# A change to a kernel

A Trainium2 kernel in raw Bass. Each change is traced through the code before it is run; then its result is given, and at the end why.

## The inputs

From the reference program:

~~~python
kernel_name = 'mk_decoder_preln_d1_seqx_r8_14d6cb'
~~~

The reference program's inputs, by name, type and shape:

~~~text
x: float32 [8, 128, 256]
ctx_2048: float32 [8, 128, 256]
L0_attn_W_dq: float32 [256, 128]
L0_attn_W_uq: float32 [128, 224]
L0_attn_W_qr: float32 [128, 32]
L0_attn_W_dkv: float32 [256, 170]
L0_attn_W_ukv: float32 [170, 480]
L0_attn_W_kr: float32 [256, 32]
L0_attn_W_o: float32 [256, 256]
L0_attn_q_ln_w: float32 [128]
L0_attn_q_ln_b: float32 [128]
L0_attn_kv_ln_w: float32 [170]
L0_attn_kv_ln_b: float32 [170]
L0_xattn_Wh: float32 [2, 128, 128]
L0_xattn_wg_w: float32 [256, 256]
L0_xattn_wo_w: float32 [256, 256]
L0_xattn_gn_gamma: float32 [256]
L0_xattn_gn_beta: float32 [256]
L0_ffn_gate_w: float32 [16, 256]
L0_ffn_w_gate_up: float32 [16, 256, 352]
L0_ffn_w_down: float32 [16, 176, 256]
L0_ffn_shared_gate_up: float32 [256, 704]
L0_ffn_shared_down: float32 [352, 256]
~~~

## The kernel

This version passes the check below. Parts that the changes do not touch are left out, as marked.

~~~python
import numpy as np
import concourse.bass as bass
from concourse import mybir
from contextlib import ExitStack
T = 128
B = 8
D = 256
KD = D // 128
H, DH = 16, 16
HN = 14
NOPE = HN * DH
ROPE = (H - HN) * DH
QP = D // 2
KP = 2 * D // 3
KPH = KP // 2
MW = QP + KP + 2 * ROPE
QW = D + ROPE
CH = 4
NC = H // CH
# ... lines 20 to 22 left out
I = 176
# ... lines 24 to 28 left out
LN_EPS, GN_EPS = 1e-5, 1e-3
# ... lines 30 to 35 left out
C_ID, C_ROPE, C_HEAD, C_DECAY = 0, 128, 128 + 4 * DH, 128 + 4 * DH + 8
# ... lines 37 to 73 left out
def decoder_layer(nc, x, x_t, ctx_in, table, table_b, table_r, w_m, w_q, w_kv, w_out, ln_q, ln_kv, wh, wh_t, wg, wo, gn,
# ... lines 75 to 78 left out
    with ctx:
        def sb(name, shape, dt=f32):
            return ctx.enter_context(nc.sbuf_tensor(name, shape, dt))
        def sem(name):
            return ctx.enter_context(nc.semaphore(name))
        ffn_in = nc.dram_tensor("ffn_in", [B * T, D], f32).ap()
        expert_out = nc.dram_tensor("expert_out", [DUMMY + BLOCKS * T, D], f32).ap()
        tab = sb("tab", [128, C_N])
        wm_s = sb("wm_s", [128, KD, MW])
        idf = tab[:, C_ID:C_ID + 128]
        tabr = wm_s[:].rearrange("p k n -> p (k n)")[:, 0:R_N]
# ... lines 90 to 96 stand in the diff
        lnq_s = sb("lnq_s", [128, 2])
        lnkv_s = sb("lnkv_s", [KPH, 2, 2])
        wh_s = sb("wh_s", [128, XH, HD])
        wg_s = sb("wg_s", [128, KD, D])
        wo_s = sb("wo_s", [128, KD, D])
        gn_s = sb("gn_s", [128, KD, 2])
        gate_s = sb("gate_s", [128, KD, 32])
        gu_s = sb("gu_s", [128, KD, E, 2 * I])
        dn_s = sb("dn_s", [IH, 2, E, D])
        sgu_s = sb("sgu_s", [128, KD, 2 * SI])
        x_s = sb("x_s", [128, B, D])
# ... lines 108 to 115 left out
        lat = sb("lat", [128, 2, QP + KP])
        cqT = sb("cqT", [128, 2, T])
        ckvT = sb("ckvT", [KPH, 2, 2, T])
        qk = sb("qk", [128, 2, 2 * D])
# ... lines 120 to 124 left out
        prT = sb("prT", [128, PR, CH, T])
        rden = sb("rden", [128, 2, H])
        den = sb("den", [128, 2, H])
        oT = sb("oT", [128, 2, KD, T])
        xb = sb("xb", [128, 2, D])
        bxT = sb("bxT", [128, 2, KD, T])
        cT = qx_s[:].rearrange("p b k t -> p (b k t)")[:, 0:B * D].rearrange("p (h b t) -> p h b t", h=XH, b=B)
        wht_s, whm_s = bxT[:, 0], bxT[:, 1]
        xTr = gu_s[:, 1, E // 2:, :].rearrange("p e n -> p (e n)")[:, 0:KD * B * T].rearrange(
            "p (k b t) -> p k b t", k=KD, b=B)
# ... lines 135 to 140 stand in the diff
        agp = sb("agp", [128, 2, 2, 2, 2])
# ... lines 142 to 149 stand in the diff
        NX = 3
        XPARTS = [(0, 1), (1, 2), (2, 8)]
        ld_x = [sem(f"ld_x{i}") for i in range(NX)]
        (ld_table, ld_table_b, ld_w_m, ld_w_q, ld_w_kv, ld_ln, ld_w_out, ld_ctx0, ld_ctx1, ld_wh, ld_wh_t,
         ld_wg_wo, ld_gate, ld_shared, ld_gate_up, ld_down) = [sem(n) for n in (
            "ld_table ld_table_b ld_w_m ld_w_q ld_w_kv ld_ln ld_w_out ld_ctx0 ld_ctx1 ld_wh ld_wh_t ld_wg_wo ld_gate "
            "ld_shared ld_gate_up ld_down").split()]
        ld_table_r, ld_identity, ld_x_t = sem("ld_table_r"), sem("ld_identity"), [sem(f"ld_x_t{i}") for i in range(2)]
        ld_decay = sem("ld_decay")
        pe_w_mean, dve_centred, dve_latents = sem("pe_w_mean"), sem("dve_centred"), sem("dve_latents")
        dve_block_hot, act_block_numbers, pool_block_numbers = sem("dve_block_hot"), sem("act_block_numbers"), sem("pool_block_numbers")
        set_ones, set_pool, set_mean = sem("set_ones"), sem("set_pool"), sem("set_mean")
        (pe_latents, pe_latents_T, pe_keys_values, pe_queries, pe_qk_T, pe_scores, pe_probs_T,
         pe_weighed, pe_rden_T, pe_attn_out, pe_x1_T, pe_cross_scores) = [sem(n) for n in (
            "pe_latents pe_latents_T pe_keys_values pe_queries pe_qk_T pe_scores pe_probs_T pe_weighed "
            "pe_rden_T pe_attn_out pe_x1_T pe_cross_scores").split()]
        pe_gates, dve_gates, act_last_gates = sem("pe_gates"), sem("dve_gates"), sem("act_last_gates")
        pe_wh_square, pe_ctx_keys, pe_ctx_values = sem("pe_wh_square"), sem("pe_ctx_keys"), sem("pe_ctx_values")
        chain = sem("chain")
        (dve_x_var, dve_queries, dve_qk_T, dve_row_max, dve_x1, dve_x1_var,
         dve_x1_normed, dve_latents_var, dve_latents_normed, dve_attn_normed, dve_rden) = [sem(n) for n in (
            "dve_x_var dve_queries dve_qk_T dve_row_max dve_x1 dve_x1_var dve_x1_normed "
            "dve_latents_var dve_latents_normed dve_attn_normed dve_rden").split()]
        (act_exp, act_keys_values, act_rden_T, act_probs_T, act_x1_T,
# ... lines 174 to 181 stand in the diff
            "dve_decayed pe_mix dve_mix_var pool_mix_rstd dve_mix_normed pe_mix_T act_mix_T pool_gated "
            "pe_cross_out dve_x2_var pool_x2_rstd dve_ffn_in pe_ffn_in_T act_ffn_in_T pe_logits").split()]
        pe_logits_T, act_logits_T = sem("pe_logits_T"), sem("act_logits_T")
        dve_x2, pe_shared_up = sem("dve_x2"), sem("pe_shared_up")
        (dve_logits, act_router_exp, dve_top2, pe_counts, dve_block_experts) = [sem(n) for n in (
            "dve_logits act_router_exp dve_top2 pe_counts dve_block_experts").split()]
        dve_slot_hot, pe_slot_table, dve_rows, dma_ffn_in = [sem(n) for n in "dve_slot_hot pe_slot_table dve_rows dma_ffn_in".split()]
        act_shared_silu, dve_shared_hidden, pe_shared_down, dve_shared_added = [sem(n) for n in (
            "act_shared_silu dve_shared_hidden pe_shared_down dve_shared_added").split()]
        dma_gathered = [sem(f"dma_gathered{i}") for i in range(RB)]
        dma_scattered = [sem(f"dma_scattered{i}") for i in range(RB)]
        (pe_block_T, dve_block_T, pe_expert_up, act_expert_silu, dve_hidden, pe_hidden_T, act_hidden_T,
         pe_expert_down, act_expert_out) = [sem(n) for n in (
            "pe_block_T dve_block_T pe_expert_up act_expert_silu dve_hidden pe_hidden_T act_hidden_T "
            "pe_expert_down act_expert_out").split()]
        dma_token_outputs = [sem(f"dma_token_outputs{i}") for i in range(B)]
        dve_ring = sem("dve_ring")
        dve_first_sum, dve_second_sum, dma_out = sem("dve_first_sum"), sem("dve_second_sum"), sem("dma_out")
# ... lines 200 to 202 left out
            return flat[:, at:at + cols]
        prr = [pr_s[:].rearrange("p r h t -> p (r h t)"), 0]
        ptr = [prT[:].rearrange("p r h t -> p (r h t)"), 0]
        qtr = [qkT[:].rearrange("p r h t -> p (r h t)"), 0]
        qkr = [qk[:].rearrange("p r t -> p (r t)"), 0]
        aT, atmp = sb("aT", [128, XH, T])[:], sb("atmp", [128, XH, T])[:]
        yh = [xh, xb]
        yT = [xT, bxT]
        zT = [oT, prr[0][:, 0:KD * 2 * T].rearrange("p (k b t) -> p k b t", k=KD, b=2)]
        mix_bank = [0, 6, 7, 1]
# ... lines 213 to 219 stand in the diff
        ffn_bank = lambda q: bank[4 if q < PAIRS - 1 else 2]
        xfT = ck_s
        lgx = carve(qtr, B * E + B)
        lg, second_gap = lgx[:, 0:B * E].rearrange("p (t e) -> p t e", t=B), lgx[:, B * E:]
        exx = carve(qtr, B * E + B)
        ex, second_exp = exx[:, 0:B * E].rearrange("p (t e) -> p t e", t=B), exx[:, B * E:]
        rest = carve(qtr, B * E).rearrange("p (t e) -> p t e", t=B)
        s8 = sb("s8", [128, 8, B])
        oh = carve(qtr, 2 * B * E).rearrange("p (k t e) -> p k t e", k=2, t=B)
        lgT = carve(qtr, 2 * B * E)
# ... lines 230 to 263 left out
        def xpart(b):
            return [i for i, (lo, hi) in enumerate(XPARTS) if lo <= b < hi][0]
        block = ctx.enter_context(nc.Block())
        @block.sync
        def _(sp):
            xv = x.rearrange("b p d -> p b d")
            sp.dma_start(wm_s[:], w_m.rearrange("(k p) n -> p k n", p=128)).then_inc(ld_w_m, 16)
            sp.dma_start(x_s[:, 0:1, :], xv[:, 0:1, :]).then_inc(ld_x[0], 16)
# ... lines 272 to 274 left out
            sp.dma_start(x_s[:, 1:2, :], xv[:, 1:2, :]).then_inc(ld_x[1], 16)
# ... lines 276 to 278 left out
            sp.dma_start(x_s[:, 2:8, :], xv[:, 2:8, :]).then_inc(ld_x[2], 16)
# ... lines 280 to 313 left out
            for t in range(B - 2):
                sp.wait_ge(dve_second_sum, t + 1)
                sp.dma_start(out[t, :, :], x_s[:, t, :]).then_inc(dma_out, 16)
            sp.wait_ge(dve_shared_added, PAIRS)
            sp.dma_start(out[B - 2, :, :], x_s[:, B - 2, :]).then_inc(dma_out, 16)
            for r in range(RB):
                sp.wait_ge(dma_scattered[r], 16 * len(range(r, BLOCKS, RB)))
            sp.wait_ge(dma_out, 16 * B)
        @block.gpsimd
        def _(pool):
            nc.gpsimd.memset(halfpow[:], -0.5).then_inc(set_pool, 1)
            nc.gpsimd.memset(v_s[:], 0.0).then_inc(set_pool, 1)
            pool.wait_ge(set_pool, 2)
            def rsqrt(kind, b, ready, done):
                pool.wait_ge(ready, b + 1)
                nc.gpsimd.tensor_tensor(rs[:, kind, b % 2, :], ve[:, kind, b % 2, :], halfpow[:, 0:1],
# ... lines 330 to 336 stand in the diff
                    pool.wait_ge(pe_rden_T, b)
# ... lines 338 to 345 stand in the diff
                if tiles(i + 2):
                    rsqrt_latent(i + 2)
                if tiles(i - 1):
                    rsqrt(LX1, i - 1, dve_x1_var, pool_x1_rstd)
            spread_rden(B - 1)
            rsqrt(LX1, B - 1, dve_x1_var, pool_x1_rstd)
            def rsqrt_pair(kind, q, ready, done):
                pool.wait_ge(ready, q + 1)
                nc.gpsimd.tensor_tensor(rsp[:, kind, q % 2, :], vep[:, kind, q % 2, :], halfpow[:, 0:2], ALU.pow).then_inc(done, 1)
            def gate_mix(q):
# ... lines 356 to 375 left out
            for k in range(2):
                last = nc.gpsimd.tensor_tensor(num_b[:, 0, k * B:(k + 1) * B, :], num[:, k * B:(k + 1) * B, :],
                                               tabr[:, R_TOK:R_TOK + B].unsqueeze(2).to_broadcast([128, B, BLOCKS]), ALU.mult)
# ... lines 379 to 394 left out
        def _(pe):
            mm, tr = nc.tensor.matmul, nc.tensor.transpose
            def front_project(b):
                pe.wait_ge(ld_x_t[0 if b < 2 else 1], 16)
                if b >= 2:
                    pe.wait_ge(dve_queries, b)
                for k in range(KD):
                    if b == 0:
                        pe.wait_ge(dve_centred, k + 1)
                    last = mm(latent_bank(b)[:, 0:MW], xTr[:, k, b, :], wm_s[:, k, :], start=k == 0, stop=k == KD - 1)
                last.then_inc(pe_latents, 1)
            def weight_mean():
                pe.wait_ge(set_mean, 1)
                pe.wait_ge(ld_w_m, 16)
                for k in range(KD):
                    last = mm(bank[2][:, 0:MW], mean_w[:], wm_s[:, k, :], start=k == 0, stop=k == KD - 1)
                last.then_inc(pe_w_mean, 1)
            def latent_transpose(b):
                pe.wait_ge(dve_latents_normed, b + 1)
                tr(latent_bank(b)[:, 0:T], lat[:, b % 2, 0:QP], idf)
                for k in range(2):
                    last = tr(latent_bank(b)[0:KPH, (k + 1) * T:(k + 2) * T],
# ... lines 417 to 435 stand in the diff
                pe.wait_ge(act_keys_values, b + 1)
                if b == 1:
                    pe.wait_ge(act_ctx_keys, 4)
                if b == 2:
                    pe.wait_ge(act_ctx_values, 4)
                for k in range(4):
                    last = tr(qk_bank(b)[:, k * T:(k + 1) * T], qk[:, b % 2, k * 128:(k + 1) * 128], idf)
                last.then_inc(pe_qk_T, 1)
# ... lines 444 to 449 stand in the diff
                pe.wait_ge(dve_qk_T, b + 1)
                for g in range(2):
                    for r in range(NC):
                        rows = slice(32 * r, 32 * r + 32)
                        last = mm(score_bank(r)[:, g * 2 * T:(g + 1) * 2 * T].rearrange("p (h k) -> p h k", h=2),
                                  qkT[rows, b % 2, g, :], kbd[rows, b % 2, g, :, :], start=False, stop=g == 1,
                                  skip_group_check=True)
                last.then_inc(pe_scores, 1)
            def prob_transpose(n):
# ... lines 459 to 461 left out
                for h in range(CH):
                    last = tr(bank[2][:, h * T:(h + 1) * T], pr_s[:, n % 2, h, :], idf)
                last.then_inc(pe_probs_T, 1)
            def weigh_values(n):
                b, c = n // NC, n % NC
# ... lines 467 to 470 left out
                for h in range(CH):
                    v0 = (4 * half + h) * 2 * DH
                    v0 = VB - DH + v0 if par else v0
                    last = mm(bank[6][2 * DH * h:2 * DH * (h + 1), half * T:(half + 1) * T],
                              v_s[:, b % 3].rearrange("p a n -> p (a n)")[:, v0:v0 + 2 * DH], prT[:, n % PR, h, :],
                              start=c == 0, stop=c == NC - 1, skip_group_check=True)
# ... lines 477 to 479 left out
            def rden_transpose(b):
                pe.wait_ge(pool_rden_spread, b + 1)
                for k in range(KD):
                    last = mm(bank[6][:, (KD + k) * T:(KD + k + 1) * T], rdx[:, k * T:(k + 1) * T], idf,
                              start=False, stop=False, is_transpose=True, skip_group_check=True)
                last.then_inc(pe_rden_T, 1)
            def out_project(b):
                pe.wait_ge(dve_attn_normed, b + 1)
                pe.wait_ge(dve_qk_T, min(b + 3, B))
                if b == B - 2:
                    pe.wait_ge(act_x1_T, b)
                if b == B - 1:
                    pe.wait_ge(act_exp, NC * B - 2)
                for k in range(KD):
                    last = mm(out_bank(b)[:, 0:D], oT[:, b % 2, k, :], wout_s[:, k, :], start=k == 0, stop=k == KD - 1)
# ... lines 495 to 508 stand in the diff
                if b == 0:
                    pe.wait_ge(act_exp, NC * B - 3)
                for h in range(XH):
                    last = mm(bank[7][:, h * T:(h + 1) * T], ck_s[:, h, b, :], qx_s[:, b, XH + h, :],
                              start=b == 0 and h == 0, stop=b == B - 1, skip_group_check=True)
                last.then_inc(pe_cross_scores, 1)
            def wh_square():
                pe.wait_ge(ld_wh_t, 16)
                for h in range(XH):
# ... lines 518 to 526 left out
            def ctx_values(g, j):
                if g == 0:
                    pe.wait_ge(ld_wh, 16)
                    pe.wait_ge(act_ctx_keys, j + 1)
                else:
                    pe.wait_ge(act_keys_values, 3) if j else pe.wait_ge(dve_qk_T, 2)
                for u in range(2):
                    for h in range(XH):
                        last = mm(ctx_value_bank(g, j)[:, u * D + h * HD:u * D + (h + 1) * HD],
                                  cT[:, h, 4 * g + 2 * j + u, :], wh_s[:, h, :], start=True, stop=True)
                last.then_inc(pe_ctx_values, 1)
            def gates(q, m):
                if m == 0:
                    pe.wait_ge(act_x1_T, 2 * q + 2)
# ... lines 541 to 546 left out
            tiles = lambda b: 0 <= b < B
            pe.wait_ge(set_mean, 1)
            for k in range(7):
                mm(bank[7][:, 0:T], mean_w[:], mean_w[:], start=True, stop=True)
            weight_mean()
            wh_square()
            front_project(0)
            front_project(1)
            ctx_keys(0, 0)
            pe.wait_ge(ld_identity, 16)
            latent_transpose(0)
# ... lines 558 to 598 stand in the diff
                if tiles(i - 1):
                    pe.wait_ge(act_rden_T, i)
                    weigh_values(n - 2)
                    weigh_values(n - 1)
                if i == B - 1:
                    gates(2, 0)
                    gates(2, 1)
                if tiles(i + 1):
                    qk_transpose(i + 1)
# ... lines 608 to 631 stand in the diff
            rden_transpose(B - 1)
            cross_transpose(B - 2)
            cross_scores(0)
            cross_scores(1)
            out_project(B - 1)
            for b in range(2, B - 1):
                cross_scores(b)
            cross_transpose(B - 1)
            cross_scores(B - 1)
            gates(3, 0)
# ... lines 642 to 648 left out
            def mix_transpose(q):
# ... lines 650 to 652 left out
                for b in range(2):
                    for k in range(KD):
                        last = tr(bank[2][:, (2 * k + b) * T:(2 * k + b + 1) * T],
                                  yh[q % 2][:, b, k * 128:(k + 1) * 128], idf)
# ... lines 657 to 666 left out
            def ffn_transpose(q):
# ... lines 668 to 670 left out
                elif q:
                    pe.wait_ge(act_ffn_in_T, q)
                for b in range(2):
                    for k in range(KD):
                        last = tr(ffn_bank(q)[:, (2 * k + b) * T:(2 * k + b + 1) * T],
                                  x1_s[:, 2 * q + b, k * 128:(k + 1) * 128], idf)
# ... lines 677 to 685 left out
            def logits_transpose():
                pe.wait_ge(act_logits_T, 1)
                for b in range(2):
                    last = tr(bank[5][:, (2 + b) * T:(3 + b) * T], lgT[:, b * T:(b + 1) * T], idf)
                last.then_inc(pe_logits, 1)
            def shared_up(q, c, halves=(0, 1)):
# ... lines 692 to 695 left out
                elif q:
# ... lines 697 to 714 left out
            def count_pairs():
# ... lines 716 to 718 left out
                for t in range(B - 1):
                    mm(rank[:, (t + 1) * E:].rearrange("p (t e) -> p t e", e=E), onesb[:],
                       mb[:, t:t + 1, :].to_broadcast([128, B - 1 - t, E]), start=t == 0, stop=False,
# ... lines 722 to 736 left out
            def block_transpose(i):
# ... lines 738 to 741 left out
                for k in range(KD):
                    last = tr(bank[6 + i % 2][:, k * T:(k + 1) * T], bx[:, slot, k * 128:(k + 1) * 128], idf)
                last.then_inc(pe_block_T, 1)
            def hidden_transpose(i):
# ... lines 746 to 750 left out
                for k in range(2):
                    last = tr(hidden_bank(i)[0:IH, k * T:(k + 1) * T], bh[:, i % 2, k * IH:(k + 1) * IH], idf)
# ... lines 753 to 851 left out
        def _(act):
            copy = lambda o, i: nc.scalar.activation(o, i, ACT.Copy)
            def exps(n):
                act.wait_ge(dve_row_max, n + 1)
                if n >= 2:
                    act.wait_ge(pe_probs_T, n - 1)
                if n >= 2 * NC and n % NC == 0:
                    act.wait_ge(dve_rden, n // NC - 1)
                for h in range(CH):
                    d0 = n % NC // 2 * 8 + 2 * h + n % 2
                    last = nc.scalar.activation(pr_s[:, n % 2, h, :], score_bank(n)[:, h * T:(h + 1) * T], ACT.Exp,
                                                bias=mx[:, n % 4, h:h + 1], accum_out=den[:, n // NC % 2, d0:d0 + 1])
                last.then_inc(act_exp, 1)
            def kv_out(b):
                act.wait_ge(pe_keys_values, b + 1)
                if b >= 2:
                    act.wait_ge(pe_qk_T, b - 1)
                if b >= 3:
                    act.wait_ge(pe_weighed, NC * (b - 2))
                copy(qk[:, b % 2, D:D + NOPE], bank[3][:, 0:NOPE])
                copy(v_s[:, b % 3, :, 0:VB - DH].rearrange("p a (h e) -> p a h e", h=8)[:, :, :, 0:DH],
                     bank[3][:, NOPE:NOPE + D].rearrange("p (a h d) -> p a h d", a=2, h=8)).then_inc(act_keys_values, 1)
            def rdT_out(b):
                act.wait_ge(pe_rden_T, b + 1)
                if b >= 1:
                    act.wait_ge(dve_attn_normed, b)
                copy(rdT, bank[6][:, KD * T:2 * KD * T]).then_inc(act_rden_T, 1)
            def prT_out(n):
                act.wait_ge(pe_probs_T, n + 1)
                if n >= PR:
                    act.wait_ge(pe_weighed, n - PR + 1)
                copy(prT[:, n % PR, :, :].rearrange("p k t -> p (k t)"), bank[2][:]).then_inc(act_probs_T, 1)
# ... lines 884 to 890 stand in the diff
                                     ACT.Relu).then_inc(act_last_gates, 1)
            def latents_out(b):
                act.wait_ge(pe_latents_T, b + 1)
                nc.scalar.activation(cqT[:, b % 2, :], latent_bank(b)[:, 0:T], ACT.Identity, scale=lnq_s[:, 0:1], bias=lnq_s[:, 1:2])
                for k in range(2):
                    last = nc.scalar.activation(ckvT[:, b % 2, k, :], latent_bank(b)[0:KPH, (k + 1) * T:(k + 2) * T],
                                                ACT.Identity, scale=lnkv_s[:, k, 0:1], bias=lnkv_s[:, k, 1:2])
                last.then_inc(act_latents, 1)
            def wh_square_out():
                act.wait_ge(pe_wh_square, 1)
# ... lines 901 to 908 left out
            tiles = lambda b: 0 <= b < B
# ... lines 910 to 914 left out
            act.dma_start(wq_s[:], w_q).then_inc(ld_w_q, 16)
            wh_square_out()
            ctx_keys_out(0, 0)
            act.wait_ge(ld_ln, 32)
            latents_out(0)
            ctx_keys_out(0, 1)
            kv_out(0)
            latents_out(1)
            ctx_values_out(0, 0)
# ... lines 924 to 950 stand in the diff
            prT_out(NC * B - 1)
            rdT_out(B - 1)
            x1T_out(B - 2)
            x1T_out(B - 1)
            def yT_out(q):
                act.wait_ge(pe_mix_T, q + 1)
                if q >= 2:
                    act.wait_ge(pool_gated, q - 1)
                for k in range(KD):
# ... lines 960 to 1030 left out
            act.dma_start(out[B - 1, :, :], x_s[:, B - 1, :]).then_inc(dma_out, 16)
        @block.vector
        def _(dve):
            V = nc.vector
            count = [0]
            def link(ins):
                count[0] += 1
                ins.then_inc(chain, 1)
                dve.wait_ge(chain, count[0])
            def variance(kind, b, src, eps, done):
                link(V.bn_stats(st[:, 0, :], src))
                link(V.bn_aggr(ag[:, kind, b % 2, :], st[:, 0, :]))
                V.tensor_scalar_add(ve[:, kind, b % 2, :], ag[:, kind, b % 2, 1:2], eps).then_inc(done, 1)
            def normalize(kind, b, o, src):
                return V.tensor_scalar(o, src, ag[:, kind, b % 2, 0:1], rs[:, kind, b % 2, :], ALU.subtract, ALU.mult)
            def x_variance(b):
# ... lines 1047 to 1053 stand in the diff
                    dve.wait_ge(act_exp, n - 3)
                V.tensor_reduce(mx[:, n % 4, :], score_bank(n)[:].rearrange("p (h k) -> p h k", h=CH), op=ALU.max,
                                axis=AX.X, negate=True).then_inc(dve_row_max, 1)
            def qk_out(b):
                dve.wait_ge(pe_qk_T, b + 1)
                if b >= 2:
                    dve.wait_ge(pe_scores, b - 1)
                V.tensor_copy(qkT[:, b % 2, 0:2, :], qk_bank(b)[:, 0:2 * T].rearrange("p (g t) -> p g t", g=2))
                for g in range(2):
                    last = V.tensor_tensor(kbd[:, b % 2, g, :, :],
                                           qk_bank(b)[:, (2 + g) * T:(3 + g) * T].unsqueeze(1).to_broadcast([128, 2, T]),
                                           tab[:, C_HEAD:C_HEAD + 2].unsqueeze(2).to_broadcast([128, 2, T]), ALU.mult)
                last.then_inc(dve_qk_T, 1)
            def rope(which, src, dst, done, scale=None):
                t = rope_t[:, which, :]
                cs = tab[:, C_ROPE:C_ROPE + 2 * ROPE]
                if scale is None:
                    link(V.tensor_tensor(t, src, cs, ALU.mult))
                else:
                    link(V.scalar_tensor_tensor(t, src, scale, cs, ALU.mult, ALU.mult))
                V.tensor_tensor(dst, t[:, 0:ROPE], t[:, ROPE:2 * ROPE], ALU.add).then_inc(done, 1)
            def q_out(b):
                dve.wait_ge(pe_queries, b + 1)
                if b >= 2:
                    dve.wait_ge(pe_qk_T, b - 1)
                link(V.tensor_copy(qk[:, b % 2, 0:NOPE], latent_bank(b)[:, 0:NOPE]))
                rope(0, latent_bank(b)[:, NOPE:NOPE + 2 * ROPE], qk[:, b % 2, NOPE:D], dve_queries)
            def latent_variance(b):
                dve.wait_ge(pe_latents, b + 1)
                V.bn_stats(st[:, 0, :], latent_bank(b)[:, 0:QP])
# ... lines 1084 to 1091 stand in the diff
                    dve.wait_ge(pe_latents_T, b - 1)
                    dve.wait_ge(pe_qk_T, b - 1)
                dve.wait_ge(pool_latents_rstd, b + 1)
# ... lines 1095 to 1104 stand in the diff
                                           lnkv_s[:, k, 0:1], lnkv_s[:, k, 1:2], ALU.mult, ALU.add)
                last.then_inc(dve_latents, 1)
            def centre_weights():
                dve.wait_ge(pe_w_mean, 1)
                for k in range(KD):
                    V.tensor_tensor(wm_s[:, k, :], wm_s[:, k, :], bank[2][:, 0:MW], ALU.subtract).then_inc(dve_centred, 1)
            def denominators(b):
                dve.wait_ge(act_exp, NC * (b + 1))
                if b >= 2:
                    dve.wait_ge(pool_rden_spread, b - 1)
# ... lines 1115 to 1119 left out
            def out_normalize(b):
                dve.wait_ge(pe_weighed, NC * (b + 1))
# ... lines 1122 to 1125 left out
            def residual_attention(b):
                dve.wait_ge(pe_attn_out, b + 1)
                V.tensor_tensor(x1_s[:, b, :], bank[3 if b < B - 1 else 0][:, 0:D], x_s[:, b, :], ALU.add).then_inc(dve_x1, 1)
            def x1_variance(b):
                dve.wait_ge(dve_x1, b + 1)
                variance(LX1, b, x1_s[:, b, :], LN_EPS, dve_x1_var)
            def x1_normalize(b):
                dve.wait_ge(pool_x1_rstd, b + 1)
                if b >= 2:
                    dve.wait_ge(pe_x1_T, b - 1)
                normalize(LX1, b, xb[:, b % 2, :], x1_s[:, b, :]).then_inc(dve_x1_normed, 1)
            V.memset(onesb[:], 1.0).then_inc(set_ones, 1)
            V.memset(mean_w[:], 1.0 / D).then_inc(set_mean, 1)
            x_variance(0)
            centre_weights()
            latent_variance(0)
            dve.wait_ge(ld_table, 16)
            latent_normalize(0)
            x_variance(1)
            latent_variance(1)
# ... lines 1146 to 1159 stand in the diff
                if tiles(i + 2):
                    latent_variance(i + 2)
                if i >= B - 2:
                    gates_out(i - (B - 2))
                if tiles(i - 1):
                    out_normalize(i - 1)
                if i == B - 1:
                    gates_out(2)
                if tiles(i + 1):
                    qk_out(i + 1)
                if tiles(i + 2):
# ... lines 1171 to 1183 stand in the diff
            x1_variance(B - 1)
            x1_normalize(B - 1)
            dve.wait_ge(pe_cross_scores, B)
            dve.wait_ge(ld_decay, 16)
            link(V.tensor_tensor(atmp, bank[7][:, 0:XH * T].rearrange("p (h t) -> p h t", h=XH),
                                 tab[:, C_DECAY:C_DECAY + XH * T].rearrange("p (h t) -> p h t", h=XH), ALU.mult))
            link(V.scalar_tensor_tensor(aT, atmp, -1.0, atmp, ALU.mult, ALU.max))
            V.tensor_scalar_max(aT, aT, 1.0).then_inc(dve_decayed, 1)
            def variance_pair(kind, q, src, eps, done):
                V.bn_stats(st[:, 0, :], src[:, 0, :])
                link(V.bn_stats(st[:, 1, :], src[:, 1, :]))
                V.bn_aggr(agp[:, kind, q % 2, 0, :], st[:, 0, :])
                link(V.bn_aggr(agp[:, kind, q % 2, 1, :], st[:, 1, :]))
# ... lines 1197 to 1213 left out
            def ffn_variance(q):
                dve.wait_ge(pe_cross_out, q + 1)
                V.tensor_tensor(x_s[:, 2 * q:2 * q + 2, :].rearrange("p b d -> p (b d)"), bank[cross_bank[q % 2]][:],
# ... lines 1217 to 1220 left out
                variance_pair(FFN, q, x_s[:, 2 * q:2 * q + 2, :], LN_EPS, dve_x2_var)
            def ffn_normalize(q):
                dve.wait_ge(pool_x2_rstd, q + 1)
                normalize_pair(FFN, q, x1_s[:, 2 * q:2 * q + 2, :], x_s[:, 2 * q:2 * q + 2, :]).then_inc(dve_ffn_in, 1)
# ... lines 1225 to 1231 left out
            def shared_add(q):
                dve.wait_ge(pe_shared_down, q + 1)
                pair = x_s[:, 2 * q:2 * q + 2, :].rearrange("p b d -> p (b d)")
# ... lines 1235 to 1251 left out
            iota = tab[:, C_IOTA:C_IOTA + E].unsqueeze(1).to_broadcast([128, B, E])
            wide = lambda s: s.unsqueeze(2).to_broadcast([128, B, E])
# ... lines 1254 to 1281 left out
            link(V.tensor_tensor(c, bank[2][:, B * E:(B + 1) * E].unsqueeze(2).to_broadcast([128, E, B]),
                                 tabr[:, R_THR:R_THR + B].unsqueeze(1).to_broadcast([128, E, B]), ALU.is_gt))
            link(V.reduce_sum(nb[:, 0, :], c, AX.X))
            link(V.tensor_tensor(cmp, nb[:, 0, :].unsqueeze(1).to_broadcast([128, E, E]),
# ... lines 1286 to 1289 left out
            link(V.tensor_tensor(t128[:, 0], bank[2][:, 0:B * E].rearrange("p (t e) -> p t e", e=E),
                                 nb[:, 2, :].unsqueeze(1).to_broadcast([128, B, E]), ALU.add))
            link(V.tensor_tensor(ohp, t128[:, 0:1].to_broadcast([128, 2, B, E]), oh, ALU.mult))
# ... lines 1293 to 1297 left out
            V.tensor_tensor(num, tabr[:, R_BLK:R_BLK + BLOCKS].unsqueeze(1).to_broadcast([128, 2 * B, BLOCKS]),
                                 posf[:, 2, :].unsqueeze(2).to_broadcast([128, 2 * B, BLOCKS]), ALU.is_equal).then_inc(dve_block_hot, 1)
            V.tensor_tensor(hot, tabr[:, R_SLOT:R_SLOT + T].unsqueeze(1).to_broadcast([128, 2 * B, T]),
                            posf[:, 1, :].unsqueeze(2).to_broadcast([128, 2 * B, T]), ALU.is_equal).then_inc(dve_slot_hot, 1)
# ... lines 1302 to 1317 left out
            link(V.tensor_tensor(bcmp, nb[0:1, 1, :].unsqueeze(1).to_broadcast([1, BLOCKS, E]),
                                 tabr[0:1, R_BLK:R_BLK + BLOCKS].unsqueeze(2).to_broadcast([1, BLOCKS, E]), ALU.is_le))
# ... lines 1320 to 1336 left out
            def weigh_pair(t):
                dve.wait_ge(dve_shared_added, min(t // 2 + 1, PAIRS - 1))
                for k in range(2):
                    for u in (t, t + 1):
                        dve.wait_ge(dve_first_sum, u + 1) if k else dve.wait_ge(dma_token_outputs[u], 16)
                        V.scalar_tensor_tensor(x_s[:, u, :], yg[u][:, k, :], top_w[k][:, u:u + 1], x_s[:, u, :],
# ... lines 1343 to 1363 left out
            for b in range(2):
# ... lines 1365 to 1367 left out
                V.tensor_tensor(x_s[:, t, :], last_pair_out(b), x_s[:, t, :], ALU.add).then_inc(dve_shared_added, 1)
def kernel(**inputs):
# ... lines 1370 to 1380 left out
    arrays = {
# ... lines 1382 to 1389 left out
        "w_kv": _np.concatenate([g[a + "W_ukv"][:, :NOPE],
                                 by_quadrant(g[a + "W_ukv"][:, NOPE:]).transpose(0, 3, 2, 1, 4, 5).reshape(KP, D)], 1),
# ... lines 1392 to 1415 left out
~~~

## The check

Each version is built for the chip and then run in the instruction-level simulator with its race detector on. The run must end, and the outputs must be finite and agree with the reference within bounds. A version can fail by a data race, a semaphore race, a deadlock, NaN or inf, wrong values, a read of memory that it has not written, or a refusal by the build. The simulator fills memory that was never written with NaN and refuses most reads of bytes that still belong to an earlier tile. The race detector takes semaphore waits and drains, with what follows from them, as order. Queue order serves between TensorE's matmuls and transposes, except in the row-tile case below; on another engine it does not order a compute instruction's write after an earlier compute instruction's read, whatever the distance. It also counts as data races, when nothing orders them, two engines on one PSUM bank and 32-partition quadrant, reads included; two matmuls from different row tiles of one tiling mode into one bank and quadrant; and two Pool instructions in which different Q7 cores both read or both write the same 16 partitions, the cores being counted from each operand's start partition. A wait on an engine's compute instruction covers its earlier compute instructions. Most reads of SBUF or PSUM bytes last written under another tensor's name are refused, padding included.

## Change 1, to the kernel above

~~~diff
--- before.py
+++ after.py
@@ -90,7 +90,7 @@
         tabb = sb("tabb", [128, 3 * 128], bf16)
         maskb, trib, idb = (tabb[:, i * 128:(i + 1) * 128] for i in range(3))
         onesb = sb("onesb", [128, 128], bf16)
-        halfpow = sb("halfpow", [128, 3])
+        halfpow = sb("halfpow", [128, B])
         wq_s = sb("wq_s", [128, QW])
         wkv_s = sb("wkv_s", [KPH, 2, NOPE + D])
         wout_s = sb("wout_s", [128, KD, D])
@@ -135,6 +135,7 @@
         rdx = bxT[:, 1].rearrange("p k t -> p (k t)")
         rdT = bxT[:, 0].rearrange("p k t -> p (k t)")
         st = sb("st", [128, 2, 6])
+        stx, agx = sb("stx", [128, B, 6]), sb("agx", [128, B, 2])
         ag = sb("ag", [128, 2, 2, 2])
         ve = sb("ve", [128, 2, 2, 1])
         rs = sb("rs", [128, 2, 2, 1])
@@ -142,8 +143,10 @@
         vep = sb("vep", [128, 2, 2, 2])
         rsp = sb("rsp", [128, 2, 2, 2])
         ag2 = sb("ag2", [128, 2, 2, 2])
-        ve2 = sb("ve2", [128, 2, 3])
-        rs2 = sb("rs2", [128, 2, 3])
+        vex = sb("vex", [128, B])
+        rsx = sb("rsx", [128, B])
+        ve2 = sb("ve2", [128, 2, 2])
+        rs2 = sb("rs2", [128, 2, 2])
         LX, LX1 = range(2)
         MIX, FFN = range(2)
         bank = [ctx.enter_context(nc.psum_tensor(f"bank{i}", [128, 512], f32)) for i in range(8)]
@@ -174,8 +177,8 @@
          act_latents, act_wh_square, act_ctx_keys, act_ctx_values) = [sem(n) for n in (
             "act_exp act_keys_values act_rden_T act_probs_T act_x1_T "
             "act_latents act_wh_square act_ctx_keys act_ctx_values").split()]
-        (pool_latents_rstd, pool_x1_rstd, pool_rden_spread) = [sem(n) for n in (
-            "pool_latents_rstd pool_x1_rstd pool_rden_spread").split()]
+        (pool_latents_rstd, pool_x_rstd, pool_x1_rstd, pool_rden_spread) = [sem(n) for n in (
+            "pool_latents_rstd pool_x_rstd pool_x1_rstd pool_rden_spread").split()]
         (dve_decayed, pe_mix, dve_mix_var, pool_mix_rstd, dve_mix_normed, pe_mix_T, act_mix_T,
          pool_gated, pe_cross_out, dve_x2_var, pool_x2_rstd, dve_ffn_in, pe_ffn_in_T, act_ffn_in_T,
          pe_logits) = [sem(n) for n in (
@@ -213,7 +216,7 @@
         latent_bank = lambda b: bank[6 if b == 1 else 4]
         score_bank = lambda n: bank[(7, 0, 1, 5)[n % NC]]
         qk_bank = lambda b: bank[3 if b else 5]
-        x1T_bank = lambda b: bank[4 if b < B - 4 else 3 if b < B - 1 else 0]
+        x1T_out_bank = lambda b: bank[3][:, D:2 * D] if b < B - 1 else bank[0][:, 0:D]
         ctx_key_bank = lambda g, h: bank[(6, 3)[h] if g else h]
         ctx_value_bank = lambda g, j: bank[3 if g else j]
         cross_bank = [3, 0]
@@ -330,7 +333,10 @@
                                         ALU.pow).then_inc(done, 1)
             def rsqrt_latent(b):
                 pool.wait_ge(dve_latents_var, b + 1)
-                nc.gpsimd.tensor_tensor(rs2[:, b % 2, :], ve2[:, b % 2, :], halfpow[:], ALU.pow).then_inc(pool_latents_rstd, 1)
+                nc.gpsimd.tensor_tensor(rs2[:, b % 2, :], ve2[:, b % 2, :], halfpow[:, 0:2], ALU.pow).then_inc(pool_latents_rstd, 1)
+            def rsqrt_x(n, lo, hi):
+                pool.wait_ge(dve_x_var, n)
+                nc.gpsimd.tensor_tensor(rsx[:, lo:hi], vex[:, lo:hi], halfpow[:, lo:hi], ALU.pow).then_inc(pool_x_rstd, 1)
             def spread_rden(b):
                 pool.wait_ge(dve_rden, b + 1)
                 if b >= 1:
@@ -338,8 +344,11 @@
                 nc.gpsimd.tensor_copy(rdx.rearrange("p (h d) -> p h d", h=H),
                                       rden[:, b % 2, :].unsqueeze(2).to_broadcast([128, H, DH])).then_inc(pool_rden_spread, 1)
             tiles = lambda b: 0 <= b < B
+            rsqrt_x(1, 0, 1)
             rsqrt_latent(0)
+            rsqrt_x(2, 1, 2)
             rsqrt_latent(1)
+            rsqrt_x(3, 2, B)
             for i in range(B):
                 if tiles(i - 1):
                     spread_rden(i - 1)
@@ -417,19 +426,19 @@
                               lat[:, b % 2, QP + k * KPH:QP + (k + 1) * KPH], idf)
                 last.then_inc(pe_latents_T, 1)
             def keys_values(b):
-                pe.wait_ge(act_latents, b + 1) if b < 2 else pe.wait_ge(dve_latents, b - 1)
                 if b == 1:
                     pe.wait_ge(act_keys_values, 1)
                 if b == 2:
                     pe.wait_ge(act_ctx_values, 3)
                 if b >= 3:
                     pe.wait_ge(dve_x1, b - 2)
+                if b >= 4:
+                    pe.wait_ge(act_x1_T, b - 3)
                 for k in range(2):
                     last = mm(bank[3][:, 0:NOPE + D], ckvT[:, b % 2, k, :], wkv_s[:, k, :], start=k == 0, stop=k == 1)
                 last.then_inc(pe_keys_values, 1)
             def queries(b):
-                if b >= 4:
-                    pe.wait_ge(act_x1_T, b - 3)
+                pe.wait_ge(act_latents, b + 1) if b < 2 else pe.wait_ge(dve_latents, b - 1)
                 mm(latent_bank(b)[:, 0:QW], cqT[:, b % 2, :], wq_s[:], start=True, stop=True).then_inc(pe_queries, 1)
             def qk_transpose(b):
                 pe.wait_ge(dve_queries, b + 1)
@@ -444,6 +453,8 @@
             def mask(b, r):
                 if b:
                     pe.wait_ge(act_exp, NC * (b - 1) + r + 1)
+                elif r == NC - 1:
+                    pe.wait_ge(dve_qk_T, 1)
                 mm(score_bank(r)[:].rearrange("p (h k) -> p h k", h=CH), idb, maskb.unsqueeze(1).to_broadcast([128, CH, T]),
                    start=True, stop=False, skip_group_check=True)
             def scores(b):
@@ -495,14 +506,12 @@
                 last.then_inc(pe_attn_out, 1)
             def cross_transpose(b):
                 pe.wait_ge(dve_x1_normed, b + 1)
-                if b < B - 4:
-                    pe.wait_ge(dve_latents, b + 3)
-                if b == B - 4:
+                if b < B - 3:
                     pe.wait_ge(dve_x1, b + 2)
-                if b == B - 3:
+                if b >= B - 3:
                     pe.wait_ge(act_x1_T, b)
                 for k in range(KD):
-                    last = tr(x1T_bank(b)[:, k * T:(k + 1) * T], xb[:, b % 2, k * 128:(k + 1) * 128], idf)
+                    last = tr(x1T_out_bank(b)[:, k * T:(k + 1) * T], xb[:, b % 2, k * 128:(k + 1) * 128], idf)
                 last.then_inc(pe_x1_T, 1)
             def cross_scores(b):
                 pe.wait_ge(act_x1_T, b + 1)
@@ -558,41 +567,41 @@
             ctx_keys(0, 1)
             pe.wait_ge(ld_w_q, 16)
             pe.wait_ge(ld_w_kv, 16)
+            queries(0)
             keys_values(0)
-            queries(0)
             latent_transpose(1)
             ctx_values(0, 0)
             qk_transpose(0)
             ctx_values(0, 1)
-            keys_values(1)
-            queries(1)
             pe.wait_ge(ld_table_b, 16)
             mask(0, 0)
             pe.wait_ge(act_ctx_values, 2)
             mask(0, 1)
             mask(0, 2)
-            pe.wait_ge(dve_qk_T, 1)
             for i in range(B):
                 n = NC * i
                 mask(i, 3)
                 scores(i)
-                if i == B - 1:
-                    cross_transpose(i - 2)
+                if tiles(i + 1):
+                    queries(i + 1)
                 if tiles(i - 1):
                     prob_transpose(n - 1)
                     rden_transpose(i - 1)
+                if tiles(i + 1):
+                    keys_values(i + 1)
                 if i == B - 2:
                     pe.wait_ge(ld_wg_wo, 48)
                     gates(0, 0)
                     gates(0, 1)
+                if tiles(i + 2):
+                    front_project(i + 2)
                 if i == 0:
                     ctx_keys(1, 0)
                     ctx_keys(1, 1)
-                if tiles(i + 2):
-                    front_project(i + 2)
                 if i == 1:
                     ctx_values(1, 1)
                 if i == B - 1:
+                    cross_transpose(i - 2)
                     gates(1, 0)
                     gates(1, 1)
                 prob_transpose(n)
@@ -608,24 +617,21 @@
                     mask(i + 1, 0)
                     mask(i + 1, 1)
                 prob_transpose(n + 1)
+                if i == 0:
+                    ctx_values(1, 0)
                 if i == 1:
                     pe.wait_ge(ld_w_out, 16)
                 if tiles(i - 1):
                     out_project(i - 1)
                 if tiles(i + 2):
                     latent_transpose(i + 2)
-                if i == 0:
-                    ctx_values(1, 0)
                 prob_transpose(n + 2)
                 weigh_values(n)
                 weigh_values(n + 1)
+                if tiles(i - 2) and i < B - 1:
+                    cross_transpose(i - 2)
                 if tiles(i + 1):
                     mask(i + 1, 2)
-                if tiles(i - 2) and i < B - 1:
-                    cross_transpose(i - 2)
-                if tiles(i + 2):
-                    keys_values(i + 2)
-                    queries(i + 2)
             prob_transpose(NC * B - 1)
             weigh_values(NC * B - 2)
             weigh_values(NC * B - 1)
@@ -884,7 +890,7 @@
             def x1T_out(b):
                 act.wait_ge(pe_x1_T, b + 1)
                 copy(qx_s[:, b, XH:XH + KD, :].rearrange("p k t -> p (k t)"),
-                     x1T_bank(b)[:, 0:D]).then_inc(act_x1_T, 1)
+                     x1T_out_bank(b)).then_inc(act_x1_T, 1)
             def last_gates_out():
                 act.wait_ge(pe_gates, PAIRS)
                 nc.scalar.activation(qx_s[:, B - 2:B, 0:KD, :], bank[4][:].rearrange("p (k b t) -> p b k t", k=KD, b=2),
@@ -924,27 +930,27 @@
             ctx_values_out(0, 1)
             for i in range(B):
                 n = NC * i
-                if tiles(i + 1):
-                    kv_out(i + 1)
-                if i == B - 1:
-                    x1T_out(i - 2)
                 if tiles(i - 1):
                     prT_out(n - 1)
                 exps(n)
+                if tiles(i + 1):
+                    kv_out(i + 1)
                 if i == 0:
                     ctx_keys_out(1, 0)
                     ctx_keys_out(1, 1)
                 if i == 1:
                     ctx_values_out(1, 1)
+                if i == B - 1:
+                    x1T_out(i - 2)
                 if tiles(i - 1):
                     rdT_out(i - 1)
                 exps(n + 1)
                 prT_out(n)
                 exps(n + 2)
                 prT_out(n + 1)
-                exps(n + 3)
                 if i == 0:
                     ctx_values_out(1, 0)
+                exps(n + 3)
                 prT_out(n + 2)
                 if tiles(i - 2) and i < B - 1:
                     x1T_out(i - 2)
@@ -1047,7 +1053,16 @@
                 dve.wait_ge(ld_x[xpart(b)], 16)
                 link(V.bn_stats(st[:, 0, :], x_s[:, b, :]))
                 link(V.bn_aggr(ag[:, LX, b % 2, :], st[:, 0, :]))
-                V.tensor_scalar_add(ve2[:, b % 2, 2:3], ag[:, LX, b % 2, 1:2], LN_EPS).then_inc(dve_x_var, 1)
+                V.tensor_scalar_add(vex[:, b:b + 1], ag[:, LX, b % 2, 1:2], LN_EPS).then_inc(dve_x_var, 1)
+            def x_variances(lo, hi):
+                dve.wait_ge(ld_x[xpart(lo)], 16)
+                for b in range(lo, hi):
+                    last = V.bn_stats(stx[:, b, :], x_s[:, b, :])
+                link(last)
+                for b in range(lo, hi):
+                    last = V.bn_aggr(agx[:, b, :], stx[:, b, :])
+                link(last)
+                V.tensor_scalar_add(vex[:, lo:hi], agx[:, lo:hi, 1], LN_EPS).then_inc(dve_x_var, 1)
             def row_max(n):
                 dve.wait_ge(pe_scores, n // NC + 1)
                 if n >= 4:
@@ -1084,8 +1099,8 @@
                 link(V.bn_stats(st[:, 1, :], latent_bank(b)[:, QP:QP + KP]))
                 V.bn_aggr(ag2[:, b % 2, 0, :], st[:, 0, :])
                 link(V.bn_aggr(ag2[:, b % 2, 1, :], st[:, 1, :]))
-                dve.wait_ge(dve_x_var, b + 1)
-                V.scalar_tensor_tensor(ve2[:, b % 2, 0:2], ve2[:, b % 2, 2:3].to_broadcast([128, 2]), LN_EPS,
+                dve.wait_ge(dve_x_var, min(b + 1, 3))
+                V.scalar_tensor_tensor(ve2[:, b % 2, :], vex[:, b:b + 1].to_broadcast([128, 2]), LN_EPS,
                                        ag2[:, b % 2, :, 1], ALU.mult, ALU.add).then_inc(dve_latents_var, 1)
             def latent_normalize(b):
                 if b >= 2:
@@ -1095,10 +1110,11 @@
                 for j, (lo, hi) in enumerate(((0, QP), (QP, QP + KP))):
                     V.tensor_scalar(lat[:, b % 2, lo:hi], latent_bank(b)[:, lo:hi], ag2[:, b % 2, j, 0:1],
                                     rs2[:, b % 2, j:j + 1], ALU.subtract, ALU.mult)
-                rope(1, latent_bank(b)[:, QP + KP:MW], qk[:, b % 2, D + NOPE:2 * D], dve_latents_normed, rs2[:, b % 2, 2:3])
+                dve.wait_ge(pool_x_rstd, min(b + 1, 3))
+                rope(1, latent_bank(b)[:, QP + KP:MW], qk[:, b % 2, D + NOPE:2 * D], dve_latents_normed, rsx[:, b:b + 1])
             def latents_out(b):
                 dve.wait_ge(pe_latents_T, b + 1)
-                dve.wait_ge(pe_queries, b - 1)
+                dve.wait_ge(pe_keys_values, b - 1)
                 V.tensor_scalar(cqT[:, b % 2, :], latent_bank(b)[:, 0:T], lnq_s[:, 0:1], lnq_s[:, 1:2], ALU.mult, ALU.add)
                 for k in range(2):
                     last = V.tensor_scalar(ckvT[:, b % 2, k, :], latent_bank(b)[0:KPH, (k + 1) * T:(k + 2) * T],
@@ -1146,14 +1162,15 @@
             latent_normalize(1)
             q_out(0)
             qk_out(0)
-            x_variance(2)
+            x_variances(2, B)
             tiles = lambda b: 0 <= b < B
             for i in range(B):
                 if tiles(i - 1):
                     denominators(i - 1)
+                row_max(NC * i)
                 if tiles(i + 1):
                     q_out(i + 1)
-                for r in range(NC):
+                for r in range(1, NC):
                     row_max(NC * i + r)
                 if i == 0:
                     dve.wait_ge(ld_ln, 32)
@@ -1171,13 +1188,11 @@
                     latent_normalize(i + 2)
                 if tiles(i - 1):
                     residual_attention(i - 1)
+                    x1_variance(i - 1)
                 if tiles(i + 2):
                     latents_out(i + 2)
                 if tiles(i - 1):
-                    x1_variance(i - 1)
                     x1_normalize(i - 1)
-                if tiles(i + 3):
-                    x_variance(i + 3)
             denominators(B - 1)
             out_normalize(B - 1)
             residual_attention(B - 1)
~~~

### Trace

1. Hunks in order.
- `halfpow` grows from 3 to 8 columns.
- New SBUF `stx [128,8,6]`, `agx [128,8,2]`, `vex`, `rsx` `[128,8]`; `ve2` and `rs2` shrink to `[128,2,2]`. New semaphore `pool_x_rstd`.
- `x1T_out_bank`: bank 3 columns 256:512 for b<7, bank 0 for b=7.
- Pool: `rsqrt_x` is called three times before the loop; `rsqrt_latent` covers two columns.
- PE: the latents wait moves from `keys_values` to `queries`; `keys_values` gains `act_x1_T`; `mask` gains `dve_qk_T`; `cross_transpose` waits change. `queries`, `keys_values`, `front_project`, `ctx_values(1,0)`, `cross_transpose` and `mask(i+1,2)` change places.
- ACT: `kv_out`, `x1T_out(5)` and `ctx_values_out(1,0)` move.
- DVE: `x_variances(2,B)`; `latent_variance`, `latent_normalize` and `latents_out` waits; `row_max(4i)` goes before `q_out`; `x1_variance` moves up.

2. x statistics. DVE runs `x_variance(0)`, `x_variance(1)`, then `x_variances(2,8)`, so `dve_x_var` ends at 3. The last one waits on `ld_x[xpart(2)]`, part (2,8), which covers all six tiles. Six `bn_stats` write `stx`, and `link(last)` waits for the last of them; a wait on an instruction covers the earlier ones. The `bn_aggr` group is closed the same way. `agx[:, 2:8, 1]` and `vex[:, 2:8]` are both [128,6]. Columns 0 and 1 of `stx` and `agx` are never read.

3. Pool side. `rsqrt_x(1,0,1)`, `(2,1,2)`, `(3,2,8)` wait for 1, 2, 3 and write all eight `rsx` columns. `memset(halfpow[:], -0.5)` fills the whole new width, and `pool.wait_ge(set_pool, 2)` precedes the reads. `latent_normalize(b)` waits on `pool_x_rstd` at 1, 2, 3, 3 and so on, which matches the column it reads. Can Pool and DVE block each other? Pool holds at `dve_x_var` 3 after `rsqrt_latent(1)`; before reaching `x_variances`, DVE needs only `pool_latents_rstd` 2 and `pool_x_rstd` 2, both issued earlier. Nothing blocks.

4. `ve2[:, b % 2, :]` is two wide, from `vex[:, b:b+1].to_broadcast([128, 2])` and `ag2[..., 1]`: the same value as before. `latent_variance(2)` rewrites slot 0 after `latent_normalize(0)` waited for `pool_latents_rstd` 1, so Pool's read is over. Space grows by about 0.3 KiB per partition; the total cannot be formed from the printed lines.

5. Start of PE. `queries(0)` waits `act_latents` 1, then writes bank 4; `keys_values(0)` follows and inherits that wait. `mask(0,3)` writes bank 5, which is `qk_bank(0)`; the removed `dve_qk_T` 1 wait is replaced by the `elif r == NC - 1` branch. `mask(0,1)` and `mask(0,2)` still follow `act_ctx_values` 2.

6. Trip i=0. `queries(1)` waits `act_latents` 2 and writes bank 6. `ctx_keys(1,0)` also writes bank 6: could `q_out(1)` still be reading? `front_project(2)` now stands before it and waits `dve_queries` 2, which is `q_out(1)`. DVE reaches `q_out(1)` after `row_max(0)`, which needs only `scores(0)`, so this is both ordered and live.

7. `ctx_keys(1,1)` writes bank 3, which `kv_out(1)` reads. Its body is left out, so its wait is not visible. ACT runs `exps(0)`, `kv_out(1)`, then `ctx_keys_out(1,·)`, so a wait for `act_keys_values` 2 would be reachable. No fault can be shown here. `qk_transpose(1)` waits `act_keys_values` 2 and `act_ctx_keys` 4. `ctx_values(1,0)` waits `dve_qk_T` 2, set by `qk_out(1)`, whose predecessor `latent_variance(2)` needs `front_project(2)`, already issued. ACT takes it out after `prT_out(1)`, and PE has issued `prob_transpose(1)` first. No cycle forms.

8. Trip i=1. `queries(2)` waits `dve_latents` 1, from DVE's trip 0. `keys_values(2)` waits `act_ctx_values` 3, given in ACT's trip 0. `ctx_values(1,1)` waits `act_keys_values` 3, and ACT does `exps(4)`, `kv_out(2)`, `ctx_values_out(1,1)` in that order.

9. Bank 3, middle trip i=4. `keys_values(5)` follows `qk_transpose(4)`, `out_project(2)` and `cross_transpose(1)`. `scores(4)` waited `dve_qk_T` 5; `dve_x1` 3 covers `residual_attention(2)`; `act_x1_T` 2 covers `x1T_out(1)`. Then `qk_transpose(5)` waits `act_keys_values` 6, `out_project(3)` waits `dve_qk_T` 6, and `cross_transpose(2)` waits `dve_x1` 4, so DVE's read of the same bank is over before PE writes the upper half. `keys_values(4)` at i=3 is the first that needs `act_x1_T` 1, and has it; `keys_values(3)` has no transpose ahead of it.

10. Bank 3 at the end. At i=6 `cross_transpose(4)` waits `dve_x1` 6. At i=7 `cross_transpose(5)` waits `act_x1_T` 5. `out_project(6)` waits `act_x1_T` 6; ACT's `x1T_out(5)` comes after `exps(28)` and before `rdT_out(6)`, and needs only the transpose issued before `prob_transpose(28)`. `cross_transpose(6)` waits `dve_x1_normed` 7, behind `residual_attention(6)`. `cross_transpose(7)` uses bank 0 behind `dve_x1_normed` 8.

11. Bank 4. `queries(i+1)` follows `latents_out(i+1)` through `dve_latents`; `front_project(i+2)` waits `dve_queries` i+2. x1T no longer lives there, so dropping `act_x1_T` from `queries` loses nothing. Some of the waits inside `gates` are left out.

12. Reuse of `cqT` and `ckvT`. `latents_out(b)` waits `pe_keys_values` b-1, the completion of `keys_values(b-2)`. `queries(b-2)` stands before it on PE, and the Trainium skill's TensorE page states that matmuls complete in program order. Both readers are covered. The new count is reached a full trip earlier, so no deadlock arises.

13. ACT and DVE moves. `kv_out(i+1)` waits `pe_weighed` 4(i-1), reached in PE's trip i-1. `exps(4i)` waits `row_max(4i)`, now earlier. `x1_variance(b)` waits `dve_x1` b+1, which covers `x1_normalize(b-2)`'s read of `ag`; `ve` was released by `pool_x1_rstd`. `st` was last read by linked `bn_aggr` instructions. `x1T_out(0)` overwrites part of `cT` only after `pe_x1_T` 1, which PE gives after `ctx_values(1,1)`.

14. Weighing. No fault follows from the printed lines. The riskiest new access is x1T in bank 3 beside the attention output, closed by `pe.wait_ge(dve_x1, b + 2)` and by `pe.wait_ge(act_x1_T, b - 3)` in `keys_values`. The remaining doubt lies in the left-out waits of `ctx_keys` and `gates`, and in loads that may count `pe_queries`. The forecast is a pass.

Verdict before the run: it passes the check (chance of passing: 84 in 100).

### Result

The version passed the check. It also gave the right result on a Trainium2 chip.

## Why change 1 passed

A near version failed with a data race:

~~~text
PsumBankConflict: PSUM bank conflict (core 0): PE WRITE(bank5) and the earlier DVE READ(bank5) both use PSUM bank 5, partitions 0-31, and nothing orders them: the earlier instruction is DVE instruction #34 and engine PE is only synchronized with DVE instructions through #31.
Prior Instruction I-3804 : DVE TensorTensor out=[dt.float32@kbd_set+256:[[1024, 128], [1, 256]]] in=[dt.float32@bank5_set+384:[[512, 128], [0, 2], [1, 128]], dt.float32@tab_set+192:[[472, 128], [1, 2], [0, 128]]] op=AluOpType.mult  update:S[dve_qk_T]++1
[cut]
~~~

From that version to this one:

~~~diff
--- before.py
+++ after.py
@@ -454,4 +454,6 @@
                 if b:
                     pe.wait_ge(act_exp, NC * (b - 1) + r + 1)
+                elif r == NC - 1:
+                    pe.wait_ge(dve_qk_T, 1)
                 mm(score_bank(r)[:].rearrange("p (h k) -> p h k", h=CH), idb, maskb.unsqueeze(1).to_broadcast([128, CH, T]),
                    start=True, stop=False, skip_group_check=True)
@@ -505,5 +507,6 @@
             def cross_transpose(b):
                 pe.wait_ge(dve_x1_normed, b + 1)
-                pe.wait_ge(dve_qk_T, min(b + 4, B))
+                if b < B - 3:
+                    pe.wait_ge(dve_x1, b + 2)
                 if b >= B - 3:
                     pe.wait_ge(act_x1_T, b)
@@ -621,6 +624,4 @@
                 if tiles(i - 1):
                     out_project(i - 1)
-                if tiles(i - 2) and i < B - 1:
-                    cross_transpose(i - 2)
                 if tiles(i + 2):
                     latent_transpose(i + 2)
@@ -628,4 +629,6 @@
                 weigh_values(n)
                 weigh_values(n + 1)
+                if tiles(i - 2) and i < B - 1:
+                    cross_transpose(i - 2)
                 if tiles(i + 1):
                     mask(i + 1, 2)
~~~

The easiest place to break was bank 5 at the start of the loop. `qk_bank(0)` is bank 5, and `score_bank(3)` is bank 5 too. `qk_out(0)` on DVE reads it, and `mask(0,3)` on PE overwrites it. The change removes the bare `pe.wait_ge(dve_qk_T, 1)` that stood before the loop. The next such wait is in `scores(0)`, which PE issues after `mask(0, 3)`, too late to protect it. For b = 0 the `act_exp` wait in `mask` is skipped as well. The new branch `elif r == NC - 1: pe.wait_ge(dve_qk_T, 1)` restores the order.

The near version lacks that branch, and its run shows the result. The message gives a DVE TensorTensor reading bank5+384 and writing kbd+256, with `update:S[dve_qk_T]++1`. That is the g = 1 product of `qk_out(0)`, whose columns start at (2+1)·128 = 384 and whose increment is the first of `dve_qk_T`. PE was synchronized only through DVE instruction #31, and this one is #34. The PE instruction is cut off, but between `qk_transpose(0)` and the `dve_qk_T` wait in `scores(0)` the printed code has only one PE write to bank 5, `mask(0, 3)`. The other lines that differ concern `cross_transpose`, which writes banks 3 and 0.

The rule that two engines may not share a PSUM bank and quadrant unordered comes from the check, the message and the Trainium skill's PSUM page, which makes it a hardware error.

The trace in hindsight. The forecast was right. Step 5 decided it: it found that `mask(0,3)` writes `qk_bank(0)` and that the `elif` branch replaces the removed wait, which is what the near version lacked. Step 14 ranked bank 3 as the riskiest access instead; the near run's message concerns bank 5 only. 

Step 7 rested on the left-out body of `ctx_keys`, step 11 on the waits inside `gates`, and step 4 could not form the space total. The pass settles these for the simulator and the build. It also shows that no left-out wait, such as one on `pe_queries`, deadlocks or races there. The chip's right result is separate evidence, for that run alone.

To carry over. When a bare wait before a loop is removed, find the first instruction after it that writes the bank the wait protected, and check that in the first trip, where a guard such as `if b:` skips the usual one, this instruction still has a wait of its own or stands behind another wait or an explicit drain that covers the earlier access.
